# A change to a kernel

A Trainium2 kernel in Tile. Each change is traced through the code before it is run; then its result is given, and at the end why.

## The inputs

From the reference program:

~~~python
kernel_name = 'mk_adj_resnorm_d4_adj_64_2a66e1'
~~~

The reference program's inputs, by name, type and shape:

~~~text
x: float32 [8, 2048, 64]
adj: int32 [2048, 2048]
L0_gnn_W: float32 [64, 64]
L0_gnn_a: float32 [128, 1]
L0_gnn_node_weights: float32 [2048]
L0_gnn_node_bias: float32 [2048]
L0_gnn_ln_gamma: float32 [64]
L0_gnn_ln_beta: float32 [64]
L1_gnn_W: float32 [64, 64]
L1_gnn_a: float32 [128, 1]
L2_gnn_W: float32 [64, 64]
L2_gnn_a: float32 [128, 1]
L3_gnn_w0: float32 [1, 1]
L3_gnn_b0: float32 [1]
L3_gnn_wa: float32 [64]
L3_gnn_ba: float32 [64]
~~~

## The kernel

This version passes the check below. Parts that the changes do not touch are left out, as marked.

~~~python
from contextlib import ExitStack
import concourse.bass as bass
import concourse.tile as tile
from concourse import mybir
from concourse.masks import make_identity
from concourse._compat import with_exitstack
F32 = mybir.dt.float32
BF16 = mybir.dt.bfloat16
U8 = mybir.dt.uint8
FP8 = mybir.dt.float8e4
I32 = mybir.dt.int32
AF = mybir.ActivationFunctionType
ALU = mybir.AluOpType
AX = mybir.AxisListType
P = 128
# ... lines 16 to 32 left out
def gnn4_kernel(ctx: ExitStack, tc: tile.TileContext, t, out):
    nc = tc.nc
    x_in, adjT = t["x"], t["adjT"]
    B, N, F = x_in.shape
    K = N // P
    K2 = K // 2
    F1 = F + 1
    NCH = N // 512
# ... lines 41 to 47 stand in the diff
    psE = ctx.enter_context(tc.tile_pool(name="psE", bufs=5, space=PSUM))
    pl = ctx.enter_context(tc.tile_pool(name="pl", bufs=1, space=PSUM))
    pm = ctx.enter_context(tc.tile_pool(name="pm", bufs=2, space=PSUM))
# ... lines 51 to 60 left out
    class Slots:
        def __init__(self, n):
            self.n = n
            self.queue = []
        def take(self, n=1):
            me = object()
            self.queue.append(me)
            while self.n < n or self.queue[0] is not me:
                yield 1
            self.queue.pop(0)
            self.n -= n
# ... lines 72 to 80 stand in the diff
    def bc_f(v, n=K, f=F):
        return v[:, :, None].to_broadcast([P, n, f])
    def bc_k(v, n=K, f=F):
        return v[:, None, :].to_broadcast([P, n, f])
    ident = consts.tile([P, P], F32, name="ident")
    make_identity(nc, ident)
# ... lines 87 to 90 left out
    class Rows:
        def __init__(self, tile_, unit):
            self.t = tile_
            self.unit = unit
            self.v = tile_[:, : K * F].rearrange("p (k f) -> p k f", k=K)
            if unit:
                self.parts = [
                    (slice(0, F - 1), self.v[:, :, 1:]),
                    (slice(F - 1, F), tile_[:, K * F + 1 :, None]),
                ]
            else:
                self.parts = [(slice(0, F), self.v)]
        def block(self, k):
            o = k * F + self.unit
            return self.t[:, o : o + F]
        def settle(self):
            if self.unit:
                pool.tensor_copy(self.parts[1][1], self.t[:, F : K * F + 1 : F, None])
                pool.memset(self.v[:, :, 0:1], 1.0)
    def rows_tile(pool, tag, name, unit=True):
        return Rows(pool.tile([P, K * F1 + 1], F32, tag=tag, name=name), unit)
    x_cur = {}
    def load_x(b):
        x = rows_tile(xpool, "x", f"x_{b}", False)
        nc.sync.dma_start(x.v, x_in[b].rearrange("(k p) f -> p k f", p=P))
        x_cur[b] = x
    load_x(0)
    work = ctx.enter_context(tc.tile_pool(name="work", bufs=2))
    early_ = ExitStack()
    early = early_.enter_context(tc.tile_pool(name="early", bufs=3))
    def dram_row(name, eng=nc.sync):
        v = consts.tile([P, F], F32, name=name + "_bc")
        src = t[name]
        eng.dma_start(v, bass.AP(tensor=src.tensor, offset=src.offset, ap=[[0, P], [1, F]]))
        return v
    nodes_r = early.tile([2 * K, P], F32, tag="rt", name="nodes_r", bufs=1)
    nc.scalar.dma_start(nodes_r[:K], t["L0_gnn_node_weights"].rearrange("(k p) -> k p", p=P))
    nc.scalar.dma_start(nodes_r[K:], t["L0_gnn_node_bias"].rearrange("(k p) -> k p", p=P))
    w0 = early.tile([P, F], F32, tag="w0", name="w0", bufs=1)
    for h in range(2):
        nc.scalar.dma_start(w0[h * F : (h + 1) * F], t["L0_gnn_W"])
    a0 = early.tile([P, 2, F], F32, tag="a0", name="a0", bufs=1)
    src = t["L0_gnn_a"]
    nc.scalar.dma_start(
        a0, bass.AP(tensor=src.tensor, offset=src.offset, ap=[[0, P], [F, 2], [1, F]])
    )
    gamma = dram_row("L0_gnn_ln_gamma")
    beta = dram_row("L0_gnn_ln_beta")
    nodes = consts.tile([P, 2 * K], F32, name="nodes")
    p = psum("p_nodes")
    pe.transpose(p[:, : 2 * K], nodes_r, ident[: 2 * K, : 2 * K])
# ... lines 142 to 144 left out
    wm = early.tile([P, 1], F32, tag="wm", name="wm", bufs=1)
    dve.tensor_reduce(wm, w0, AX.X, ALU.add)
    dve.tensor_scalar(wm, wm, 1.0 / F, None, ALU.mult)
    w0s = early.tile([P, F2], F32, tag="w0s", name="w0s", bufs=1)
    dve.tensor_scalar(w0s[:, :F], w0, wm, None, ALU.subtract)
    ga = early.tile([P, 2, F], F32, tag="ga", name="ga", bufs=1)
# ... lines 151 to 153 left out
    dve.tensor_reduce(w0s[:, F:], ga, AX.X, ALU.add)
# ... lines 155 to 159 left out
    dve.tensor_reduce(s_off, ga, AX.X, ALU.add)
# ... lines 161 to 164 left out
    zeros_h = consts.tile([P, 2 * K], BF16, name="zeros_h")
    nc.gpsimd.memset(zeros_h, 0.0)
    emptyT = consts.tile([P, 512], BF16, name="emptyT")
# ... lines 168 to 176 stand in the diff
        elif jb < K:
            raws[jb] = []
            for h in range(2):
                r = early.tile([P, N // 2], I32, tag="raw", name=f"raw_{jb}_{h}", bufs=4)
                nc.sync.dma_start(
                    r, adjT[jb * P : (jb + 1) * P, h * (N // 2) : (h + 1) * (N // 2)]
                )
                raws[jb].append(r)
    def mask(p, jb):
        for h in range(2):
            dve.tensor_scalar(
# ... lines 188 to 194 stand in the diff
        if jb >= K - 3:
            load_x(jb - K + 6)
        if jb == 0:
# ... lines 198 to 208 left out
    def empties(p):
# ... lines 210 to 215 left out
        em = tmp.tile([P, 4, NCH, 32], F32, tag="oT", name="em")
        dve.tensor_copy(
            em,
            empty.rearrange("p (c k) -> p k c", k=4)[:, :, :, None].to_broadcast([P, 4, NCH, 32]),
        )
        q = psE.tile([P, 512], F32, tag="e", name="p_empty")
        for k in range(4):
            pe.transpose(
# ... lines 224 to 233 stand in the diff
    nc.gpsimd.memset(lse_up, LSE_UP)
# ... lines 235 to 241 stand in the diff
        nc.gpsimd.memset(later[32 * c : 32 * c + 1, 0:1], 0.0)
        nc.gpsimd.memset(later[32 * c : 32 * c + 2, 1:2], 0.0)
    s_top = consts.tile([P, 2, B], F32, name="s_top")
    beyond = consts.tile([P, 1], F32, name="beyond")
    ext = consts.tile([P, 2], F32, name="ext")
    nc.gpsimd.memset(ext[:, 0:1], X_MAX)
    nc.gpsimd.memset(ext[:, 1:2], -X_MAX)
# ... lines 249 to 257 stand in the diff
    rs_w, last_w, a_cols = [], [], [None]
    for layer in range(3):
        rs = early.tile([P, F1], F32, tag="rs_w", name=f"rs_{layer}")
        last = early.tile([P, F], F32, tag="last", name=f"last_{layer}")
        rs_w.append(rs)
        last_w.append(last)
        nc.gpsimd.memset(rs, 0.0)
# ... lines 265 to 293 stand in the diff
            rr = early.tile([P, F1], F32, tag="rr", name=f"rr_{layer}", bufs=2)
            dve.memset(rr, 0.0)
            dve.tensor_tensor(rr[:, :F], rs[:, :F], last, ALU.subtract)
# ... lines 297 to 310 left out
            RH.append(rh)
            if layer == 0:
                AS.append(None)
                continue
            yield from pm_slots.take()
            p = psum(f"p_rt_{layer}")
            pe.transpose(p[:F, :P], rr[:, :F], ident)
            yield 1
            rt = early.tile([F, P], F32, tag="rt", name=f"rt_{layer}", bufs=1)
            dve.tensor_copy(rt, p[:F, :P])
            pm_slots.give()
            yield from pm_slots.take()
            p = psum(f"p_as_{layer}")
            pe.matmul(p[:, :2], lhsT=rt, rhs=a_cols[layer], start=True, stop=True)
# ... lines 325 to 330 left out
            pm_slots.give()
            AS.append(as_)
        dve.tensor_tensor(ident2, ident[:, :F], ident[:, F:], ALU.add)
        dve.tensor_scalar(l3c[:, 0:1], l3c[:, 0:1], INV_SQRT2, None, ALU.mult)
        yield 1
        yield from softplus(fext, small.tile([P, 2], F32, tag="sp", name="sp_ext", bufs=1), ext)
        dve.tensor_scalar(l3off, wa, fext[:, 0:1], None, ALU.mult)
        dve.scalar_tensor_tensor(l3off, wa, fext[:, 1:2], l3off, ALU.mult, ALU.max)
        dve.tensor_scalar(l3off, l3off, -1.0, HEADROOM, ALU.mult, ALU.add)
        yield 1
        dve.tensor_reduce(beyond, wa, AX.X, ALU.max, apply_absolute_value=True)
# ... lines 342 to 346 left out
    def inv_std(st, n, name, centered=False):
        s1, s2 = st[:, 0], st[:, 1]
# ... lines 349 to 352 left out
        else:
            dve.scalar_tensor_tensor(q, s1, 1.0 / (F * F), s1, ALU.mult, ALU.mult)
# ... lines 355 to 357 left out
        yield 3 if now[0] < 2 else 2
        if not centered:
            dve.scalar_tensor_tensor(s1, s1, -1.0 / F, s2, ALU.mult, ALU.mult)
    def stats(y, n, name):
        st = small.tile([P, 2, n], F32, tag="st", name=f"st_{name}", bufs=4)
        yield from sq_slots.take()
        sq = tmp.tile([P, n, F], F32, tag="sq", name=f"sq_{name}")
        act.activation(sq, y, AF.Square)
        dve.tensor_reduce(st[:, 0], y, AX.X, ALU.add)
        yield 1
        dve.tensor_reduce(st[:, 1], sq, AX.X, ALU.add)
        sq_slots.give()
        yield from inv_std(st, n, name)
        return st[:, 0], st[:, 1]
    def transposed(xT, sums, src, name):
        ps = []
        yield from pm_slots.take(2)
        for g in range(2):
            p = psum(f"p_xT_{name}_{g}")
            for k in range(4):
                q = 4 * g + k
                pe.transpose(p[:, k * P : (k + 1) * P], src[:, 2 * q : 2 * q + 2, :], ident)
            ps.append(p)
# ... lines 381 to 388 left out
        pm_slots.give(2)
        yield 1
    V = {}
    class Scores:
        pass
    S = {}
    def exponentials(sc, s1, s2, s, layer, b, n):
# ... lines 396 to 408 stand in the diff
        pm_slots.give()
        a = sc.mean = small.tile([P, F], BF16, tag="mean3", name=f"mean3_{n}", bufs=B + 1)
# ... lines 411 to 416 left out
        sc.whole = True
    def rows_term(sc, p, n):
        rT = small.tile([K, P], F32, tag="rT", name=f"rT_{n}")
        act.copy(rT, p)
        sc.row = dram.tile([K, P], F32, tag="row_d", name=f"row_d_{n}", bufs=B + 1)
        nc.sync.dma_start(sc.row, rT)
    def features0(b):
        n = f"0_{b}"
        x = x_cur[b].v
        xs = early.tile([P, K, F], F32, tag="xs", name=f"xs_{b}", bufs=1)
        for k in range(K):
# ... lines 428 to 434 left out
            if k == K2 - 1:
                yield 1
        yield 1
        yield from xT_slots.take()
# ... lines 439 to 444 stand in the diff
            yield from pm_slots.take(2)
            for g in (2 * half, 2 * half + 1):
# ... lines 447 to 455 left out
                ps.append((g, p))
# ... lines 457 to 461 left out
            pm_slots.give(2)
        xT_slots.give()
        yield from sq_slots.take()
# ... lines 465 to 468 left out
        dve.tensor_reduce(st[:, 1], sq, AX.X, ALU.add)
        sq_slots.give()
        yield from inv_std(st, K, f"h_{b}", centered=True)
        rs = st[:, 1]
        sc = S[0, b] = Scores()
        s = small.tile([P, 2, K], F32, tag="s0", name=f"s_{n}")
        dve.tensor_tensor(
# ... lines 476 to 482 stand in the diff
        yield 1
        rows_term(sc, p[:K, :P], n)
        pm_slots.give()
        y = rows_tile(early, "y", f"y_{b}")
        for k in range(K2):
            act.activation(y.block(k), h[:, k, :F], AF.Copy, scale=rs[:, k : k + 1])
        yield 1
        for k in range(K2, K):
            act.activation(y.block(k), h[:, k, :F], AF.Copy, scale=rs[:, k : k + 1])
        y.settle()
        V[0, b] = y
        src = y.v
        for m in (8, 4, 2, 1):
            pool.tensor_tensor(h[:, :m, :F], src[:, :m], src[:, m : 2 * m], ALU.add)
            src = h[:, :, :F]
        yield 4
# ... lines 499 to 504 stand in the diff
        n = f"{layer}_{b}"
        sc = S[layer, b] = Scores()
        yield from xT_slots.take()
        xT = tmp.tile([P, K2, P], F32, tag="xT", name=f"xTv_{n}")
        sums = small.tile([P, 2], F32, tag="sums", name=f"sumsv_{n}", bufs=4)
        yield from transposed(xT, sums, V[layer, b].v, f"{n}v")
        yield from pm_slots.take()
        p = psum(f"p_s_{n}")
        for q in range(K2):
# ... lines 514 to 516 left out
        s = p[:, : 4 * K2].rearrange("p (q r w) -> p w q r", r=2, w=2)
# ... lines 518 to 525 left out
        xT_slots.give()
        yield 2
        if layer == 2:
            g = groups2[b // NB]
            if b % NB == 0:
                g.s = small.tile([P, 2, NB, K], F32, tag="s", name=f"s_{n}")
            act.copy(g.s[:, :, b % NB].rearrange("p w (q r) -> p w q r", r=2), s)
            bg.add(mean_pieces(sc, p[:, 64 : 64 + F], n), begun=True)
# ... lines 534 to 545 stand in the diff
        return (layer, b) in V and hasattr(S.get((layer, b)), "row")
    def prepare(layer, b):
        n = f"{layer}_{b}"
        sc = S[layer, b]
        sc.r = work.tile([P, N], F32, tag="row", name=f"row_{n}")
        nc.sync.dma_start(
            sc.r, bass.AP(tensor=sc.row.tensor, offset=sc.row.offset, ap=[[0, P], [1, N]])
        )
        if layer < 2:
            sc.v = work.tile([P, K, F], F32, tag="pv", name=f"pv_{n}", bufs=2)
            pool.tensor_tensor(sc.v, V[layer, b].v, bc_f(sc.e[:, 2]), ALU.mult)
        else:
            sc.v = V[layer, b].v
    class Group:
        pass
    groups2 = [Group() for _ in range(B // NB)]
    def group(gi):
        bs = list(range(gi * NB, (gi + 1) * NB))
        g = groups2[gi]
        nm = f"g{gi}"
        s = g.s
        lc = small.tile([P, 2, NB], F32, tag="lc", name=f"lc_{nm}")
        dve.tensor_reduce(lc[:, 0], s[:, 1], AX.X, ALU.max)
        dve.tensor_reduce(lc[:, 1], s[:, 1], AX.X, ALU.min, negate=True)
        yield from pm_slots.take()
        p = psum(f"p_lc_{nm}")
        pe.transpose(p[: 2 * NB, :P], lc.rearrange("p a b -> p (a b)"), ident)
        yield 1
        lt = small.tile([2 * NB, 1], F32, tag="lt", name=f"lt_{nm}")
        dve.tensor_reduce(lt, p[: 2 * NB, :P], AX.X, ALU.max)
        pm_slots.give()
        yield 1
        yield from pm_slots.take()
        p = psum(f"p_lim_{nm}")
        pe.matmul(
            p[:, : 2 * NB],
            lhsT=lt.to_broadcast([2 * NB, P]),
            rhs=ident[: 2 * NB, : 2 * NB],
# ... lines 584 to 587 left out
        lim = small.tile([P, 2, NB], F32, tag="lim", name=f"lim_{nm}")
        dve.tensor_copy(lim, p[:, : 2 * NB].rearrange("p (a b) -> p a b", a=2))
        pm_slots.give()
        sc = small.tile([P, 4, NB], F32, tag="sc", name=f"sc_{nm}")
        dve.tensor_tensor(sc[:, 3], lim[:, 0], lim[:, 1], ALU.add)
        far = small.tile([P, 2], F32, tag="far", name=f"far_{nm}")
        dve.tensor_reduce(far[:, 0:1], sc[:, 3], AX.X, ALU.max)
        dve.tensor_scalar(far[:, 0:1], far[:, 0:1], -S2_SPAN, None, ALU.add)
        dve.tensor_tensor(beyond, beyond, far[:, 0:1], ALU.max)
        dve.tensor_scalar(sc[:, 0], sc[:, 3], SPAN, 1.0 / SPAN, ALU.max, ALU.mult)
        dve.reciprocal(sc[:, 1], sc[:, 0])
        dve.tensor_scalar(sc[:, 2], sc[:, 3], ALPHA, -80.0, ALU.mult, ALU.add)
        dve.tensor_scalar(sc[:, 2], sc[:, 2], 0.0, 40.0, ALU.max, ALU.min)
        dve.scalar_tensor_tensor(
            sc[:, 3], lim[:, 0], 1.0 - ALPHA, sc[:, 2], ALU.mult, ALU.add
        )
        yield 1
        g.s2 = small.tile([P, NB, K], F32, tag="s2", name=f"s2_{nm}")
        dve.tensor_tensor(g.s2, s[:, 1], bc_f(lim[:, 0], NB, K), ALU.subtract)
        tt = small.tile([P, NB, K], F32, tag="tt", name=f"tt_{nm}")
        dve.tensor_tensor(tt, g.s2, bc_f(sc[:, 1], NB, K), ALU.mult)
# ... lines 609 to 611 left out
        g.hi = small.tile([P, NB, K], F32, tag="hi", name=f"hi_{nm}")
# ... lines 613 to 622 left out
        p = pl.tile([P, 4 * F], F32, tag="pl", name=f"p_lse_{nm}")
# ... lines 624 to 642 left out
        pl_slots.give()
        dve.tensor_tensor(am, am, bc_k(half_ldeg, NB, K), ALU.subtract)
        dve.tensor_tensor(am, am, bc_f(sc[:, 0], NB, K), ALU.mult)
        dve.tensor_scalar(am, am, -1.0, TOP, ALU.mult, ALU.add)
        dve.scalar_tensor_tensor(
            tt, s[:, 0], 1.0 - ALPHA, bc_f(sc[:, 3], NB, K), ALU.mult, ALU.add
# ... lines 649 to 651 left out
        yield from pm_slots.take()
        p = psum(f"p_am_{nm}")
        pe.transpose(p[: NB * K, :P], am.rearrange("p b k -> p (b k)"), ident)
        amT = small.tile([NB * K, P], F32, tag="amT", name=f"amT_{nm}", bufs=1)
        yield 1
        act.copy(amT, p[: NB * K, :P])
        pm_slots.give()
        rows_d = dram.tile([NB * K, P], F32, tag="rows_d", name=f"rows_d_{nm}")
        nc.sync.dma_start(rows_d, amT)
        for i, b in enumerate(bs):
            S[2, b].row = rows_d[i * K : (i + 1) * K, :]
# ... lines 663 to 665 left out
    def unit(layer, b):
        u = Unit()
        u.layer, u.b, u.n = layer, b, f"{layer}_{b}"
        u.s = S[layer, b]
        u.acc = [psE.tile([P, 512], F32, tag="e", name=f"acc_{u.n}_{c}") for c in range(2)]
        return u
    ahead = {}
    def clamp(layer, b, jb):
        s = S[layer, b]
        i, g = b % NB, groups2[b // NB]
        w = work.tile([P, N], F32, tag="w", name=f"w_{layer}_{b}_{jb}", bufs=4)
# ... lines 677 to 679 left out
        ahead[b, jb] = w
    def exponential(b, chunk):
        jb, c = divmod(chunk, NCH)
        i, g = b % NB, groups2[b // NB]
        e = psE.tile([P, 512], F32, tag="e", name=f"e_{b}_{jb}_{c}")
        act.activation(
            e, ahead[b, jb][:, c * 512 : (c + 1) * 512], AF.Exp, bias=g.s2[:, i, jb : jb + 1]
        )
        ahead[b, jb, c] = e
    def attend(u, jb):
        s = u.s
        if u.layer < 2:
            w = work.tile([P, N], F32, tag="w", name=f"w_{u.n}_{jb}", bufs=4)
# ... lines 693 to 695 left out
        else:
            w = ahead[u.b, jb]
            if jb + 2 < K:
                clamp(u.layer, u.b, jb + 2)
# ... lines 700 to 707 stand in the diff
                sums[c],
                lhsT=s.v[:, jb, :],
                rhs=w[:, c * 512 : (c + 1) * 512],
# ... lines 711 to 713 left out
        if jb == K - 1:
            assert s.whole
            for c in range(NCH):
                rows = slice(32 * c, 32 * c + 3)
                pe.matmul(sums[c], lhsT=s.mean[rows], rhs=emptyT[rows], start=False, stop=True)
    def finish(u):
        layer, b = u.layer, u.b
        yield from o_slots.take()
# ... lines 722 to 724 left out
        if layer == 0:
            hb = early.tile([P, K, F], F32, tag="hb", name=f"hb_{u.n}", bufs=1)
            for sl, y in V[0, b].parts:
# ... lines 728 to 733 left out
        for c in range(2):
            ps = []
            yield from pm_slots.take(2)
            for s0 in (0, 2):
                p = psum(f"p_o_{u.n}_{c}_{s0}")
                for s in range(2):
                    k = s0 + s
                    pe.matmul(
                        p[:, s * 2 * F1 : (s + 1) * 2 * F1],
                        lhsT=oT[:, c, k * P : (k + 1) * P],
                        rhs=RH[layer].rearrange("p h f -> p (h f)"),
                        start=True,
# ... lines 746 to 752 stand in the diff
                dve.reciprocal(den, p4[:, :, :, F])
                if layer == 2:
                    dve.tensor_tensor(
# ... lines 756 to 760 left out
                    continue
# ... lines 762 to 769 left out
            pm_slots.give(2)
        if layer == 2:
            for sl, x in x_cur[b].parts:
                dve.scalar_tensor_tensor(o[:, :, sl], o[:, :, sl], 0.0, x, ALU.max, ALU.add)
            yield 1
        else:
# ... lines 776 to 779 left out
            yield from e_slots.take()
# ... lines 781 to 783 left out
            yield 1
            for sl, x in x_cur[b].parts:
# ... lines 786 to 796 stand in the diff
            yield 1
        else:
            yield 1
            for k in range(K):
                act.activation(
                    xn.block(k), o[:, k], AF.Identity, scale=rs[:, k : k + 1], bias=nm[:, k : k + 1]
                )
                if k % K2 == K2 - 1:
                    yield 1
            xn.settle()
        o_slots.give()
        x_cur[b] = xn
        V[layer + 1, b] = xn
# ... lines 810 to 812 left out
    pairs = []
    now = [0]
    def l3_features(b):
        if b % 2 == 0:
            q = Pair()
            q.bs, q.n, q.fm, q.ready = [b, b + 1], f"{b}", {}, 0
            pairs.append(q)
        else:
            q = pairs[-1]
        i = b % 2
# ... lines 823 to 834 stand in the diff
        dve.tensor_reduce(fs, f.rearrange("p k f -> p f k"), AX.X, ALU.add)
        yield 3
# ... lines 837 to 849 stand in the diff
        yield from pm_slots.take()
        p = psum(f"p_fm_{n}")
        pe.matmul(p[:, :F], lhsT=ones, rhs=fs, start=True, stop=True)
# ... lines 853 to 855 left out
        pm_slots.give()
        act.copy(q.v[1][:, :, i], v)
        yield 1
        pool.tensor_tensor(q.v[2][:, :, i], v, q.v[1][:, :, i], ALU.subtract)
# ... lines 860 to 866 stand in the diff
                yield 1
            q = pairs[m]
            for ib in range(K):
                if ib % K4 == 0:
                    q.nd = late.tile(
                        [P, K4, 2, 2, F], F32, tag="nd", name=f"nd_{q.n}_{ib}", bufs=2
                    )
                alone = now[0] == 3
                if alone:
                    p = psE.tile([P, 512], F32, tag="e", name=f"p_l3_{q.n}_{ib}")[:, : 4 * F]
                else:
                    yield from pl_slots.take()
                    p = pl.tile([P, 4 * F], F32, tag="pl", name=f"p_l3_{q.n}_{ib}")
                for jb in range(K):
                    for v in q.v:
                        pe.matmul(
# ... lines 883 to 885 left out
                            start=(jb == 0 and v is q.v[0]),
                            stop=(jb == K - 1 and v is q.v[2]),
                        )
                    if jb % K2 == K2 - 1:
                        yield 1 if m else 2
                act.activation(
                    q.nd[:, ib % K4],
# ... lines 893 to 895 left out
                )
                if not alone:
# ... lines 898 to 904 stand in the diff
        num, den = nd[:, :, :, 0], nd[:, :, :, 1]
        yield from e_slots.take()
        e = tmp.tile([P, K4, 2, F], F32, tag="e", name=f"e_{n}")
        for i, b in enumerate(q.bs):
            pool.tensor_tensor(e[:, :, i], bc_f(empty[:, ks], K4), bc_k(q.fm[i], K4), ALU.mult)
            pool.tensor_tensor(e[:, :, i], e[:, :, i], x_cur[b].v[:, ks], ALU.add)
        yield 1
        dve.reciprocal(den, den)
        yield 1
        yield from xT_slots.take()
        o = tmp.tile([P, K4, 2, F], F32, tag="xT", name=f"o_{n}")
        pool.tensor_tensor(o, num, den, ALU.mult)
        pool.tensor_tensor(o, o, e, ALU.add)
# ... lines 918 to 926 stand in the diff
                o[:, :, i],
            )
        xT_slots.give()
    class Streams:
        def __init__(self):
            self.all = []
        def add(self, gen, begun=False):
            self.all.append([gen, next(gen) if begun else 0])
        def step(self):
            for st in list(self.all):
                if st[1] > 0:
                    st[1] -= 1
                    continue
                try:
                    st[1] = next(st[0]) - 1
                except StopIteration:
                    self.all.remove(st)
        def run(self):
            while self.all:
# ... lines 946 to 953 left out
    todo += [(0, b) for b in range(4, B)] + [(2, 0), (2, 1)]
    todo += [(1, b) for b in range(4, B)] + [(2, b) for b in range(2, B)]
    bg = Streams()
    late = None
# ... lines 958 to 974 stand in the diff
        for layer in range(2):
            dve.tensor_scalar(s_top[:, layer], s_top[:, layer], -S_MAX[layer], None, ALU.add)
        top = small.tile([P, 2], F32, tag="top", name="top")
        dve.tensor_reduce(top[:, 0:1], s_top, AX.XY, ALU.max)
        yield 1
        yield from pm_slots.take()
        p = psum("p_top")
        pe.transpose(p[:1, :P], top[:, 0:1], ident)
        yield 1
        dve.tensor_reduce(top[0:1, 1:2], p[:1, :P], AX.X, ALU.max)
        pm_slots.give()
        dve.tensor_tensor(beyond[0:1, :], beyond[0:1, :], top[0:1, 1:2], ALU.max)
        dve.tensor_scalar(flag, beyond[0:1, :], 0.0, None, ALU.is_gt)
    for n, (layer, b) in enumerate(todo):
        if (layer, b) == (2, 1):
            early_.close()
            late = ctx.enter_context(tc.tile_pool(name="late", bufs=1))
            bg.add(l3_products())
        if (layer, b) == (2, 5):
            bg.add(flags())
        u = unit(layer, b)
# ... lines 996 to 1010 stand in the diff
                else:
                    end += [1, lambda b=b: l3_features(b)]
                if layer == 1 and b % NB == NB - 1:
                    end += [lambda b=b: group(b // NB)]
                bg.add(chain(*end), begun=True)
            elif not done and jb >= 10 and ready(*nxt):
                prepare(*nxt)
                done = True
            if done and nxt is not None and nxt[0] == 2 and jb >= K - 2:
                clamp(*nxt, jb - (K - 2))
            if layer == 0 and jb == 2 and 6 <= b + 4 < B:
                load_x(b + 4)
            if layer == 0 and jb == 6 and 2 <= b + 2 < B:
                bg.add(features0(b + 2))
            bg.step()
        while not done:
            bg.step()
            if ready(*nxt):
                prepare(*nxt)
                done = True
# ... lines 1031 to 1039 stand in the diff
@with_exitstack
def general_kernel(ctx: ExitStack, tc: tile.TileContext, t, out):
    nc = tc.nc
    x_in, adj = t["x"], t["adj"]
    B, N, F = x_in.shape
    K = N // P
    K2 = K // 2
    NCH = N // 512
    PSUM = bass.MemoryType.PSUM
    consts = ctx.enter_context(tc.tile_pool(name="consts", bufs=1))
    xpool = ctx.enter_context(tc.tile_pool(name="xpool", bufs=B + 1))
    small = ctx.enter_context(tc.tile_pool(name="small", bufs=2))
    tmp = ctx.enter_context(tc.tile_pool(name="tmp", bufs=1))
    ps = ctx.enter_context(tc.tile_pool(name="ps", bufs=4, space=PSUM))
    pacc = ctx.enter_context(tc.tile_pool(name="pacc", bufs=4, space=PSUM))
    def psum(name):
        return ps.tile([P, 512], F32, tag="ps", name=name)
    ident = consts.tile([P, P], F32, name="ident")
    make_identity(nc, ident)
    ident_h = consts.tile([P, P], BF16, name="ident_h")
    nc.vector.tensor_copy(ident_h, ident)
    ident2 = consts.tile([P, F], F32, name="ident2")
    nc.vector.tensor_add(ident2, ident[:, :F], ident[:, F:])
# ... lines 1063 to 1066 left out
    x_cur = {}
    def load_x(b):
        x = xpool.tile([P, K, F], F32, tag="x", name=f"x_{b}")
        nc.sync.dma_start(x, x_in[b].rearrange("(k p) f -> p k f", p=P))
        x_cur[b] = x
    load_x(0)
    W2, a_bc = [], []
    for layer in range(3):
        w = consts.tile([P, P], F32, name=f"w2_{layer}")
        nc.gpsimd.memset(w, 0.0)
        src = t[f"L{layer}_gnn_W"]
        nc.scalar.dma_start(w[:F, :F], src)
        nc.scalar.dma_start(w[F:, F:], src)
        W2.append(w)
        a = consts.tile([P, 2, F], F32, name=f"a_{layer}")
        src = t[f"L{layer}_gnn_a"]
        nc.scalar.dma_start(
            a, bass.AP(tensor=src.tensor, offset=src.offset, ap=[[0, P], [F, 2], [1, F]])
        )
        a_bc.append(a)
    def row_to_all(name):
        v = consts.tile([P, F], F32, name=name + "_bc")
        src = t[name]
        nc.scalar.dma_start(v, bass.AP(tensor=src.tensor, offset=src.offset, ap=[[0, P], [1, F]]))
# ... lines 1091 to 1098 left out
    nc.tensor.transpose(p[:, : 2 * K], nodes_r, ident[: 2 * K, : 2 * K])
    nc.vector.tensor_copy(nodes, p[:, : 2 * K])
    l3c = consts.tile([P, 4], F32, name="l3c")
    w0, b0 = t["L3_gnn_w0"], t["L3_gnn_b0"]
    nc.scalar.dma_start(l3c[:, 0:1], bass.AP(tensor=w0.tensor, offset=w0.offset, ap=[[0, P], [1, 1]]))
    nc.scalar.dma_start(l3c[:, 1:2], bass.AP(tensor=b0.tensor, offset=b0.offset, ap=[[0, P], [1, 1]]))
    for half in range(2):
        rows = slice(half * F, (half + 1) * F)
        for col, name in ((2, "L3_gnn_wa"), (3, "L3_gnn_ba")):
# ... lines 1108 to 1116 left out
    masks = gat.enter_context(tc.tile_pool(name="masks", bufs=1))
    edge = masks.tile([P, K, N], U8, name="edge")
    with tc.tile_pool(name="load", bufs=2) as load:
# ... lines 1120 to 1142 left out
    def bc_f(v, n=K):
        return v[:, :, None].to_broadcast([P, n, F])
    def bc_k(v, n=K):
        return v[:, None, :].to_broadcast([P, n, F])
    def normalize(dst, y, n, name):
# ... lines 1148 to 1155 left out
        rs = small.tile([P, K], F32, tag="rs", name=f"rs_{name}")
# ... lines 1157 to 1159 left out
    rows = gat.enter_context(tc.tile_pool(name="rows", bufs=2))
    work = gat.enter_context(tc.tile_pool(name="work", bufs=2))
# ... lines 1162 to 1183 left out
    def features(layer, b):
        u = Unit()
        u.layer, u.b, u.n = layer, b, f"{layer}_{b}"
# ... lines 1187 to 1221 left out
        u.s1, u.s2 = s[:, 0, :], s[:, 1, :]
# ... lines 1223 to 1241 left out
        u.top = small.tile([P, K], F32, tag="top", name=f"top_{u.n}")
# ... lines 1243 to 1304 left out
    def finish(u):
# ... lines 1306 to 1337 left out
        xn = xpool.tile([P, K, F], F32, tag="x", name=f"xn_{u.n}")
        normalize(xn, o, K, f"x_{u.n}")
        x_cur[u.b] = xn
# ... lines 1341 to 1345 left out
    for i in range(len(todo)):
        nxt = features(*todo[i + 1]) if i + 1 < len(todo) else None
# ... lines 1348 to 1357 left out
    V, fmean = {}, {}
    for b in range(B):
        y = l3.tile([P, K2, P], F32, tag="fa", name=f"f_{b}")
        r = l3.tile([P, K2, P], F32, tag="fb", name=f"r_{b}", bufs=1)
        def post(g, p, y=y, r=r):
            src = p.rearrange("p (k q) -> p k q", k=4)
# ... lines 1364 to 1391 left out
        v = l3.tile([P, K, 2, F], F32, tag="V", name=f"V_{b}", bufs=B)
        V[b] = v
        for i, src in ((0, y), (1, r)):
# ... lines 1395 to 1406 left out
        for jb in range(K):
# ... lines 1408 to 1489 left out
~~~

## The check

Each version is built for the chip and then run in the instruction-level simulator with its race detector on. The run must end, and the outputs must be finite and agree with the reference within bounds. A version can fail by a data race, a semaphore race, a deadlock, NaN or inf, wrong values, a read of memory that it has not written, or a refusal by the build. The simulator fills memory that was never written with NaN and refuses most reads of bytes that still belong to an earlier tile. Tile gives a tile its slot at its first write; tiles of one tag take their slots in the order in which the code first writes them, while other ready work may be reordered; a deadlock over slots is found when the kernel is built.

## Change 1, to the kernel above

~~~diff
--- before.py
+++ after.py
@@ -41,7 +41,7 @@
     NB = 4
     PSUM = bass.MemoryType.PSUM
     consts = ctx.enter_context(tc.tile_pool(name="consts", bufs=1))
-    xpool = ctx.enter_context(tc.tile_pool(name="xpool", bufs=B + 1))
+    xpool = ctx.enter_context(tc.tile_pool(name="xpool", bufs=B))
     small = ctx.enter_context(tc.tile_pool(name="small", bufs=2))
     tmp = ctx.enter_context(tc.tile_pool(name="tmp", bufs=1))
     dram = ctx.enter_context(tc.tile_pool(name="dram", bufs=2, space=bass.MemoryType.DRAM))
@@ -72,9 +72,10 @@
         def give(self, n=1):
             self.n += n
     pm_slots = Slots(2)
-    xT_slots, sq_slots, e_slots, o_slots, v_slots, vf_slots, pl_slots = (
+    xT_slots, h_slots, sq_slots, e_slots, o_slots, v_slots, pl_slots = (
         Slots(1) for _ in range(7)
     )
+    vf_slots = Slots(2)
     pe, dve, act, pool = (InOrder(e) for e in (nc.tensor, nc.vector, nc.scalar, nc.gpsimd))
     def psum(name):
         return pm.tile([P, 512], F32, tag="pm", name=name)
@@ -168,9 +169,9 @@
     empty = consts.tile([P, K], F32, name="empty")
     half_ldeg = consts.tile([P, K], F32, name="half_ldeg")
     raws = {}
-    FIRST = 4
+    AT_W = (0, 1, 2, 3, 6, 7, 8, 9)
     def load_raw(jb):
-        if jb < FIRST:
+        if jb in AT_W:
             r = work.tile([P, N], I32, tag="w", name=f"raw_{jb}", bufs=4)
             nc.sync.dma_start(r, adjT[jb * P : (jb + 1) * P])
             raws[jb] = [r[:, : N // 2], r[:, N // 2 :]]
@@ -188,7 +189,9 @@
                 edge[:, jb, h * (N // 2) : (h + 1) * (N // 2)],
                 raws[jb][h], 0.0, None, ALU.is_gt, saturate=False,
             )
-        if jb >= FIRST:
+        if jb < 6:
+            load_raw(jb + 6)
+        elif jb >= 10:
             load_raw(jb + 2)
         if jb == K2:
             load_x(2)
@@ -224,10 +227,10 @@
                 q[:, k * P : (k + 1) * P], em[:, k].rearrange("p c b -> p (c b)"), ident
             )
         dve.tensor_copy(emptyT, q)
-    for jb in range(FIRST):
+    for jb in range(4):
         load_raw(jb)
     load_x(1)
-    for jb in range(FIRST, FIRST + 2):
+    for jb in range(4, 6):
         load_raw(jb)
     ident2 = consts.tile([P, F], F32, name="ident2")
     lse_up = consts.tile([P, 1], F32, name="lse_up")
@@ -235,7 +238,7 @@
     RH, AS = [], []
     l3c = consts.tile([P, 2], F32, name="l3c")
     l3off = consts.tile([P, F], F32, name="l3off")
-    wa = dram_row("L3_gnn_wa")
+    wa = consts.tile([P, F], F32, name="wa_bc")
     later = consts.tile([P, 2], F32, name="later")
     nc.gpsimd.memset(later, -1.0)
     for c in range(NCH):
@@ -249,9 +252,11 @@
     fext = consts.tile([P, 2], F32, name="fext")
     def softplus(f, y, src):
         act.activation(y, src, AF.Abs, scale=l3c[:, 0:1], bias=l3c[:, 1:2])
+        yield 1
         act.activation(y, y, AF.Exp, scale=-1.0)
         yield 1
         act.activation(y, y, AF.Ln, bias=1.0)
+        yield 1
         act.activation(f, src, AF.Relu, scale=l3c[:, 0:1], bias=l3c[:, 1:2])
         yield 1
         dve.tensor_tensor(f, f, y, ALU.add)
@@ -265,29 +270,36 @@
         if layer == 0:
             nc.gpsimd.memset(last, 0.0)
             nc.gpsimd.memset(last[:, F - 1 : F], 1.0)
-            for h in range(2):
-                nc.sync.dma_start(rs[h * F : h * F + 1, :F], ident[F - 1 : F, :F])
-                nc.sync.dma_start(rs[h * F + 1 : (h + 1) * F, :F], ident[: F - 1, :F])
-            continue
-        src = t[f"L{layer}_gnn_W"]
+        else:
+            a_cols.append(
+                early.tile([F, 2], F32, tag="a_col", name=f"a_col_{layer}", bufs=2)
+            )
+    def load_constants(layer):
+        rs = rs_w[layer]
+        src = t[f"L{layer}_gnn_W"] if layer else ident
         for h in range(2):
-            nc.sync.dma_start(rs[h * F : h * F + 1, :F], src[F - 1 : F, :])
-            nc.sync.dma_start(rs[h * F + 1 : (h + 1) * F, :F], src[: F - 1, :])
+            nc.sync.dma_start(rs[h * F : h * F + 1, :F], src[F - 1 : F, :F])
+            nc.sync.dma_start(rs[h * F + 1 : (h + 1) * F, :F], src[: F - 1, :F])
+        if layer == 0:
+            return
         nc.sync.dma_start(
-            last,
+            last_w[layer],
             bass.AP(tensor=src.tensor, offset=src.offset + (F - 1) * F, ap=[[0, P], [1, F]]),
         )
-        a_col = early.tile([F, 2], F32, tag="a_col", name=f"a_col_{layer}", bufs=2)
         src = t[f"L{layer}_gnn_a"]
         nc.sync.dma_start(
-            a_col, bass.AP(tensor=src.tensor, offset=src.offset, ap=[[1, F], [F, 2]])
-        )
-        a_cols.append(a_col)
-    for i, name in ((0, "L3_gnn_w0"), (1, "L3_gnn_b0")):
-        src = t[name]
-        nc.sync.dma_start(
-            l3c[:, i : i + 1], bass.AP(tensor=src.tensor, offset=src.offset, ap=[[0, P], [1, 1]])
-        )
+            a_cols[layer], bass.AP(tensor=src.tensor, offset=src.offset, ap=[[1, F], [F, 2]])
+        )
+        if layer == 1:
+            return
+        for i, name in ((0, "L3_gnn_w0"), (1, "L3_gnn_b0")):
+            src = t[name]
+            nc.sync.dma_start(
+                l3c[:, i : i + 1],
+                bass.AP(tensor=src.tensor, offset=src.offset, ap=[[0, P], [1, 1]]),
+            )
+        src = t["L3_gnn_wa"]
+        nc.sync.dma_start(wa, bass.AP(tensor=src.tensor, offset=src.offset, ap=[[0, P], [1, F]]))
     def constants():
         for layer in range(3):
             rs, last = rs_w[layer], last_w[layer]
@@ -396,13 +408,15 @@
         sc.e = small.tile([P, 3, K], F32, tag="se", name=f"se_{n}", bufs=B + 1)
         for i, v, scale in ((0, s1, 1.0 - ALPHA), (1, s2, ALPHA - 1.0), (2, s2, 1.0)):
             act.activation(sc.e[:, i], v, AF.Exp, scale=scale)
-        dve.tensor_reduce(
-            s_top[:, layer, b : b + 1],
-            s,
-            AX.XY,
-            ALU.max,
-            apply_absolute_value=True,
-        )
+        def top():
+            dve.tensor_reduce(
+                s_top[:, layer, b : b + 1],
+                s,
+                AX.XY,
+                ALU.max,
+                apply_absolute_value=True,
+            )
+        return top
     def mean_pieces(sc, total, n):
         m = small.tile([P, F], F32, tag="mean", name=f"mean_{n}", bufs=3)
         act.activation(m, total, AF.Copy, scale=1.0 / N)
@@ -439,6 +453,7 @@
         xT = tmp.tile([P, K2, P], F32, tag="xT", name=f"xT_{b}")
         sums = small.tile([P, 2], F32, tag="sums", name=f"sums_{b}", bufs=4)
         yield from transposed(xT, sums, xs, n)
+        yield from h_slots.take()
         h = tmp.tile([P, K, F2], F32, tag="h", name=f"h_{b}")
         for half in range(2):
             ps = []
@@ -476,7 +491,7 @@
             s, h[:, :, F:].rearrange("p k w -> p w k"), bc_k(rs, 2, K), ALU.mult
         )
         dve.tensor_tensor(s, s, bc_f(s_off, 2, K), ALU.add)
-        exponentials(sc, s[:, 0], s[:, 1], s, 0, b, n)
+        exponentials(sc, s[:, 0], s[:, 1], s, 0, b, n)()
         yield from pm_slots.take()
         p = psum(f"p_r_{n}")
         pe.transpose(p[:K, :P], sc.e[:, 0], ident)
@@ -499,6 +514,7 @@
         yield from pm_slots.take()
         p = psum(f"p_mean_{n}")
         pe.matmul(p[:, :F], lhsT=ones, rhs=h[:, 0, :F], start=True, stop=True)
+        h_slots.give()
         yield 1
         yield from mean_pieces(sc, p[:, :F], n)
     def scores(layer, b):
@@ -534,12 +550,13 @@
         else:
             s1 = small.tile([P, 2, K], F32, tag="s0", name=f"s_{n}")
             act.copy(s1.rearrange("p w (q r) -> p w q r", r=2), s)
-            exponentials(sc, s1[:, 0], s1[:, 1], s1, layer, b, n)
+            top = exponentials(sc, s1[:, 0], s1[:, 1], s1, layer, b, n)
             bg.add(mean_pieces(sc, p[:, 64 : 64 + F], n), begun=True)
             yield from pm_slots.take()
             p = psum(f"p_r_{n}")
             pe.transpose(p[:K, :P], sc.e[:, 0], ident)
             yield 1
+            top()
             rows_term(sc, p[:K, :P], n)
             pm_slots.give()
     def ready(layer, b):
@@ -700,8 +717,11 @@
             for c in range(NCH):
                 sl = slice(c * 512, (c + 1) * 512)
                 dve.tensor_tensor(w[:, sl], ahead[u.b, jb, c], edge[:, jb, sl], ALU.mult)
-                if NCH * jb + c + 3 < NCH * K:
-                    exponential(u.b, NCH * jb + c + 3)
+                chunk = NCH * jb + c + 3
+                if chunk < NCH * K:
+                    exponential(u.b, chunk)
+                elif (u.b + 1, 0) in ahead:
+                    exponential(u.b + 1, chunk - NCH * K)
         sums = [u.acc[c // 2][F * (c % 2) : F * (c % 2) + F, :] for c in range(NCH)]
         for c in range(NCH):
             pe.matmul(
@@ -746,7 +766,7 @@
                         stop=True,
                     )
                 ps.append((s0, p))
-            yield 1
+            yield 2 if pairs else 1
             for s0, p in ps:
                 p4 = p[:, : 4 * F1].rearrange("p (s h f) -> p s h f", s=2, h=2)
                 den = small.tile([P, 2, 2], F32, tag="den", name=f"den_{u.n}_{c}_{s0}")
@@ -786,11 +806,11 @@
                 pool.tensor_tensor(
                     e[:, :, sl], e[:, :, sl], x, ALU.add
                 )
-            yield 2
+            yield 2 if layer else 3
             dve.scalar_tensor_tensor(o, o, 0.0, e, ALU.max, ALU.add)
             e_slots.give()
         nm, rs = yield from stats(o, K, f"x_{u.n}")
-        xn = rows_tile(xpool, "x", f"xn_{u.n}", layer < 2)
+        xn = Rows(x_cur[b].t, layer < 2)
         if layer == 2:
             dve.tensor_tensor(o, o, bc_f(rs), ALU.mult)
             dve.tensor_tensor(xn.v, o, bc_f(nm), ALU.add)
@@ -823,12 +843,13 @@
         n = f"3_{b}"
         yield from vf_slots.take()
         yield from e_slots.take()
+        yield from h_slots.take()
         f = tmp.tile([P, K, F], F32, tag="h", name=f"f_{n}")
         y = tmp.tile([P, K, F], F32, tag="e", name=f"sp_{n}")
         yield from softplus(f, y, x_cur[b].v)
         e_slots.give()
         yield 1
-        v = late.tile([P, K, 2, F], F32, tag="vf", name=f"vf_{n}")
+        v = late.tile([P, K, 2, F], F32, tag="vf", name=f"vf_{n}", bufs=2)
         pool.tensor_tensor(v[:, :, 1], f, bc_k(wa), ALU.mult)
         pool.tensor_tensor(v[:, :, 1], v[:, :, 1], bc_k(l3off), ALU.add)
         fs = small.tile([P, F], F32, tag="fs", name=f"fs_{n}")
@@ -837,13 +858,25 @@
         act.activation(v[:, :, 1], v[:, :, 1], AF.Exp)
         yield 1
         dve.tensor_tensor(v[:, :, 0], f, v[:, :, 1], ALU.mult)
+        h_slots.give()
         yield 1
         if i == 0:
-            yield from v_slots.take()
-            q.v = [
-                late.tile([P, K, 2, 2, F], BF16, tag=f"v{m}", name=f"v{m}_{q.n}")
-                for m in range(3)
-            ]
+            if b == B - 2:
+                while now[0] < 3:
+                    yield 1
+                q.v = [
+                    work.tile([P, K, 2, 2, F], BF16, tag="w", name=f"v{m}_{q.n}", bufs=4)
+                    for m in range(3)
+                ]
+            else:
+                yield from v_slots.take()
+                q.v = [
+                    late.tile([P, K, 2, 2, F], BF16, tag=f"v{m}", name=f"v{m}_{q.n}")
+                    for m in range(3)
+                ]
+        else:
+            while not hasattr(q, "v"):
+                yield 1
         act.copy(q.v[0][:, :, i], v)
         yield 1
         pool.tensor_tensor(v, v, q.v[0][:, :, i], ALU.subtract)
@@ -860,7 +893,7 @@
         vf_slots.give()
         yield 1
         q.ready += 1
-    K4 = K // 4
+    K4 = K // 8
     def l3_products():
         for m in range(B // 2):
             while len(pairs) <= m or pairs[m].ready < 2:
@@ -898,7 +931,8 @@
                     pl_slots.give()
                 if ib % K4 == K4 - 1:
                     bg.add(l3_finish(q, ib // K4, q.nd))
-            v_slots.give()
+            if m < B // 2 - 1:
+                v_slots.give()
     def l3_finish(q, r, nd):
         ks = slice(r * K4, (r + 1) * K4)
         n = f"3_{q.n}_{r}"
@@ -918,9 +952,9 @@
         e_slots.give()
         yield 1
         rows = o.rearrange("p k b f -> p (k b) f")
-        nm, rs = yield from stats(rows, K2, n)
-        pool.tensor_tensor(rows, rows, bc_f(rs, K2), ALU.mult)
-        pool.tensor_tensor(rows, rows, bc_f(nm, K2), ALU.add)
+        nm, rs = yield from stats(rows, 2 * K4, n)
+        pool.tensor_tensor(rows, rows, bc_f(rs, 2 * K4), ALU.mult)
+        pool.tensor_tensor(rows, rows, bc_f(nm, 2 * K4), ALU.add)
         for i, b in enumerate(q.bs):
             nc.sync.dma_start(
                 out[b, r * K4 * P : (r + 1) * K4 * P].rearrange("(k p) f -> p k f", p=P),
@@ -958,17 +992,23 @@
     p_deg = psE.tile([P, 512], F32, tag="e", name="p_deg")
     masks = 0
     first = features0(0)
-    plan = {1: 1, 3: 1, 4: 1, 6: 1, 9: 1, 11: 2, 12: 1}
+    plan = {1: 1, 2: 1, 3: 1, 4: 1, 7: 2, 8: 2, 9: 1}
     for i, _ in enumerate(first):
         for _ in range(plan.get(i, 0)):
             mask(p_deg, masks)
             masks += 1
+            if masks == 4:
+                load_constants(0)
+                load_constants(1)
         if i == 6:
             bg.add(features0(1))
         if i > 6:
             bg.step()
-        if (0, 0) in V and "row" in S[0, 0].__dict__ and "r" not in S[0, 0].__dict__:
-            prepare(0, 0)
+        if ready(0, 0):
+            break
+    prepare(0, 0)
+    load_constants(2)
+    bg.all.append([first, 0])
     bg.add(constants())
     flag = consts.tile([1, 1], I32, name="flag")
     def flags():
@@ -996,15 +1036,21 @@
         now[0] = layer
         nxt = todo[n + 1] if n + 1 < len(todo) else None
         done = nxt is None
+        def first_exponentials():
+            for chunk in range(3):
+                if nxt is not None and nxt[0] == 2 and (nxt[1], 0) in ahead:
+                    if (nxt[1], 0, chunk) not in ahead:
+                        exponential(nxt[1], chunk)
         for jb in range(K):
             if n == 0:
-                while masks < min(K, 8 + jb):
+                while masks < min(K, 9 + jb):
                     mask(p_deg, masks)
                     masks += 1
                     if masks == K:
                         empties(p_deg)
             attend(u, jb)
             if jb == K - 1:
+                first_exponentials()
                 end = [lambda u=u: finish(u)]
                 if layer < 2:
                     end += [2 if now[0] < 2 else 1, lambda layer=layer, b=b: scores(layer + 1, b)]
@@ -1031,9 +1077,7 @@
                 if nxt[0] == 2:
                     clamp(*nxt, 0)
                     clamp(*nxt, 1)
-        if nxt is not None and nxt[0] == 2:
-            for chunk in range(3):
-                exponential(nxt[1], chunk)
+        first_exponentials()
     now[0] = 3
     bg.run()
     return nc.values_load(flag, min_val=0, max_val=1)
~~~

### Trace

**1. The hunks, in order.**
- xpool goes from `B + 1` to `B` slots.
- `h_slots` is new, and `vf_slots` becomes 2.
- Raw adjacency tiles 6..9 move to tag "w" of `work`, and the mask/load order changes.
- `wa` is declared bare, and the constant DMAs move into `load_constants(layer)`.
- `softplus` gains two yields.
- `exponentials` returns `top`, which is called at once in `features0` and later in `scores`.
- `features0` takes and gives `h_slots`.
- `attend` starts the next unit's exponentials (psE tag "e").
- `finish` changes its yields, and `xn` reuses the tile `x_cur[b].t`.
- `l3_features` takes `h_slots`, gives "vf" `bufs=2`, and places the last pair's v tiles in `work` tag "w".
- `K4` becomes `K // 8`; the last `v_slots.give` is skipped; `stats` gets `2 * K4`.
- The start loop breaks at `ready(0, 0)`, and `first_exponentials` is added.

**2. Sizes.** The two accumulators with `c // 2` imply NCH=4, so N=2048 and K=16. F=64 follows from F2, the halves and the name. An x tile is K·65+1 = 1041 floats, 4164 bytes. One more "vf" costs 16·2·64·4 = 8192 bytes. "nd" falls from 2·4096 to 2·2048, which saves 4096. Late phase: +8192 − 4096 − 4164 = −68 bytes before padding. Early phase: minus one x tile. A v tile is 16·2·2·64·2 = 8192 bytes, equal to a "w" tile of 2048·4. Space does not grow.

**3. In-place x.** Does anything read the old `x_cur[b]` or `V[layer, b]` after `xn` is written? `features0(b)` has read it before layer 0. `prepare(1, b)` forms `sc.v` before attention. `prepare(2, b)` aliases `V[2, b].v`, whose last matmul is at jb=15, before `finish`. `finish` reads `x_cur[b].parts` before `stats`. All old reads are traced earlier, so Tile orders them as write-after-read. Only eight x tiles are ever made (loads 0; 1; 2; 3,4,5; 6,7), matching B=8 slots if B is 8.

**4. Layout switch.** The loaded tile has `unit=False` but still `K * F1 + 1` columns. For the unit layout the blocks write 1..1024, `settle` copies columns 64,128,..,1024 to 1025..1040, and the memset writes 0,64,... Every column read later has been written. At layer 2 `xn.v` covers 0..1023 again. `Rows(x_cur[b].t, ...)` takes its source before `x_cur[b] = xn`.

**5. Raw tiles.** The start loads 0..3 ("w") and 4,5 ("raw", four halves). `mask(0..5)` loads 6..11. Masks 6..9 load nothing, and masks 10..13 load 12..15. Each index is loaded once. Raws 6..9 fill the four "w" slots. Masks 0..8 are traced before `attend(u, 0)`, since `masks < min(K, 9 + jb)`, so the first attention tile can take the slot of raw 6. Mask 9 precedes `attend(u, 1)`. "raw" tiles 10 and 11 take slots whose readers, masks 4 and 5, are already traced. No slot cycle appears.

**6. Constants.** Is `wa`, `l3c`, `last_w[1]` or `a_cols` read before its DMA? `a_cols` starts `[None]` and gets entries 1 and 2. The `masks == 4` point is reached at i=4 of the plan (1,2,3,4 give one each), well before row and V of batch 0 can both exist. `load_constants(2)` comes before `bg.add(constants())`. The memsets of `rs` come earlier in the text. For layer 0 the source is `ident[F - 1 : F, :F]`, the same read as before.

**7. Start loop.** The break leaves `first` referenced, so it is not closed, and `bg.all.append([first, 0])` resumes it. `prepare(0, 0)` runs after ready. Should `first` end with no break, ready would still hold, because V and row are set within it.

**8. h slots.** `features0(1)` may hold xT while waiting for h. The h holder afterwards needs only pm and sq, whose holders give them back without needing xT. The give follows the matmul reading `h[:, 0, :F]`. In `l3_features` the give follows the multiply reading `f`; the sum over `f` is earlier.

**9. Generators of the last layer.** The even feature of pair 3 waits for `now[0] == 3`, which is set before `bg.run()`. It holds one vf, and `l3_features(7)` takes the other. Pair 2's features queued earlier and need neither. Products of pair 2 do not need pair 3 to be ready. The three "w" tiles are requested after every `attend` is traced, with four slots. `while not hasattr(q, "v")` ends once the even feature makes them. The missing final give has no taker.

**10. Exponentials ahead.** psE has 5 slots: two accumulators and three e tiles. At jb=15, c=0 asks for chunk 63, and c=1..3 ask for chunks 64..66, which become 0..2 of the next batch. Each follows the multiply freeing one tile. `clamp(*nxt, 0)` ran at jb=14 if done; otherwise the membership test skips it. `first_exponentials` tests `not in ahead`, so there are no duplicates. Coming from layer 1, three psE slots are free beside the accumulators. For (2,1) the key (2,0) is absent, since nothing of batch 2 is clamped then.

**11. Halved K4 against "nd" `bufs=2`.** Could the write of nd(r+2) be traced so early that ScalarE order closes a cycle? With m≥1 an ib takes 2 steps. If nd(r) is complete at t, nd(r+2) is first written at t+6. Without contention `l3_finish(r)` reads nd at t+3 and holds xT from t+3 to t+7, exactly the four-step spacing. A feature holds e for four steps (Abs, Exp, Ln, Relu, then the add), which can shift the read to t+7. The Square that frees the previous xT is then at t+4, before the nd write, and the feature's activations are before it too. That delay makes no cycle, though about one more step might. With m=0 the spacing is double.

**12. More contention.** Two features back to back would hold e while waiting for h. At sixteen steps per unit they are spaced wider than h's nine-step hold, unless released together by vf. Features 4 and 5 wait for v after giving h, and feature 6 alone follows. No bad pile-up is forced. Lines 349-352 and 355-357 of `inv_std` are left out.

**13. Remaining places.** `top()` reads `s1` with its "s0" tile (two slots) still current. With K4=2, r runs 0..7 and covers the 16 row blocks, and `rows` has 2·2·2... corrected: K4·2 = 4 rows, equal to `2 * K4`. The output DMA slice is K4·P = 256 rows per r, 2048 in all.

**14. Weighing.** No certain fault was found. The residual risk is a slot cycle over "nd" under ScalarE order in the product tail. The riskiest new access is the in-place `xn = Rows(x_cur[b].t, layer < 2)`, closed by the reads of `x_cur[b].parts` that precede `stats`. The forecast is a pass.

Verdict before the run: it passes the check (chance of passing: 77 in 100).

### Result

The version deadlocked.

~~~text
DeadlockException: Deadlock detected!
Tile nd_2_10_9389 (needed by I-9495, InstActivation from kernel.py::57) is waiting for a slot of tag 'nd' of pool 'late' (bufs=2); all of that tag's slots are held by nd_2_6_8968, nd_2_8_9172.
Tile p_l3_2_11_9496 (needed by I-9497, InstMatmult from kernel.py::57) is waiting for a slot of tag 'pl' of pool 'pl' (bufs=1); all of that tag's slots are held by p_l3_2_10_9390.
If the tiles on a line above must be live at the same time, raise bufs= for their tag or give some of them another tag.
  line 1528, in kernel: with _tile.TileContext(nc) as tc:
~~~

## Trying a fix

The message names the third live `nd` tile of pair 1, bs [2, 3]. With `K4 = K // 8`, 2 at K=16, `l3_products` makes an `nd` every two row blocks, so `nd_2_6`, `nd_2_8` and `nd_2_10` belong to r = 3, 4 and 5. `bufs=2` holds two. The activation that fills `nd_2_10` must wait until `l3_finish` has read `nd_2_6`. That read sits behind `e_slots` and `xT_slots`, so contention can trace it late; likely it then needs a ScalarE instruction, such as a `Square` in `stats`, queued behind the waiting activation. `p_l3_2_11` only follows: `p_l3_2_10` is read by that activation. The changed `K4` sets it off. Step 11 saw this cycle but judged the spacing sufficient. A repair must order the trace by reads, not step counts. A counter does so without the space that more buffers need.

~~~diff
--- before.py
+++ after.py
@@ -77,4 +77,5 @@
     )
     vf_slots = Slots(2)
+    nd_slots = Slots(2)
     pe, dve, act, pool = (InOrder(e) for e in (nc.tensor, nc.vector, nc.scalar, nc.gpsimd))
     def psum(name):
@@ -902,4 +903,5 @@
             for ib in range(K):
                 if ib % K4 == 0:
+                    yield from nd_slots.take()
                     q.nd = late.tile(
                         [P, K4, 2, 2, F], F32, tag="nd", name=f"nd_{q.n}_{ib}", bufs=2
@@ -949,4 +951,5 @@
         o = tmp.tile([P, K4, 2, F], F32, tag="xT", name=f"o_{n}")
         pool.tensor_tensor(o, num, den, ALU.mult)
+        nd_slots.give()
         pool.tensor_tensor(o, o, e, ALU.add)
         e_slots.give()
~~~

The third `nd` is now requested only after the multiply of `num` and `den`, the last read of the oldest one, has been traced. Its release then needs no later ScalarE instruction. The take stands before `pl_slots.take()`, so no PSUM slot is held while waiting, and `l3_finish` needs nothing from the products. Space is unchanged. The remaining risk is a later product trace meeting other queues, or a second fault of the large change now showing. Chance of passing: 83 in 100.

The patched version passed the check.

The run confirms that the counter removes the deadlock; the patched version was not run on a chip. The patch cures the fault for the check. It gives up tracing a third `nd` tile's products before the oldest tile is read. The named `Square` was marked likely: `InOrder` is in left-out lines, and no run shows that edge. The `st` tiles, `bufs=4`, have no counter of their own either, and the check passed with them as they are. "A repair must order the trace by reads" was too strong: more `nd` slots would also move each write further behind the readers, though no run tried that.

## Why change 1 failed

A rotating tile's reuse is safe when the old tile's last reader is traced before the write that takes its slot, because that reader can then wait on nothing behind the write, provided that the slots which it and the work before it need are handed over in the same way. A late reader closes a cycle only if it, or some work that it needs, also stands behind the write, and the message does not name that edge. Before the change nothing counted `nd` either: only the four `ib` trips that each tile lasted kept the readers ahead.

On a chip. The build stops while the instructions are being ordered, so no program exists and nothing reaches a chip.

The trace in hindsight. Step 11 reached the right tag and then closed it: "That delay makes no cycle, though about one more step might." It treated a delay as a single event.

By its own numbers, a finish holds xT for four steps, and a new `nd` tile comes every four steps (two trips of two). The queue therefore has no slack to recover a delay, and delays add up. Its own estimate put the delayed read at t+7, already past the write of `nd(r+2)` at t+6. The only remaining defence was that particular ScalarE work came earlier, and this was checked for one alignment only.

Step 12 then dismissed further contention with "No bad pile-up is forced". The printed code lets `l3_features` take `e_slots` and then wait at `yield from h_slots.take()`. It also makes `stats` wait for `sq_slots`, which `finish` uses too.

`pl` has `pl_slots` in the first version, but nothing printed ties the issue of an `nd` write to the trace of its reader. That absence was visible beside the changed `K4`. The patched version supplies such a tie and passed.

To carry over. When a change shortens the life of a rotating tile in step-scheduled generators, check that a credit or the code order issues the old tile's last reader before the write that reuses its slot. If only step counts separate them, add up delays at every shared slot, and treat a service time equal to the arrival interval as no margin.
